# A change to a kernel

A Trainium2 kernel in raw Bass. Each change is traced through the code before it is run; then its result is given, and at the end why.

## The inputs

From the reference program:

~~~python
kernel_name = 'mk_adj_preln_d1_adj_r2_1bc152'
_drawn_inputs = setup_inputs
def setup_inputs(seed: int=0):
    np.random.seed(seed)
    _w = jnp.asarray
    def _rec_inputs():
        import jax
        import jax.numpy as jnp
        _gk = jax.random.key(seed)
        x = -0.0002928 + 1 * jax.random.normal(jax.random.fold_in(_gk, 1), (4096, 256), jnp.float32)
        _w = (1.0 + jnp.arange(4096, dtype=jnp.float32)) ** (-0.5)
        _w = _w / _w.mean()
        _pij = jnp.clip(0.00195312 * _w[:, None] * _w[None, :], 0.0, 1.0)
        _a = jax.random.uniform(jax.random.fold_in(_gk, 2), (4096, 4096)) < _pij
        _a = jnp.logical_or(_a, jnp.swapaxes(_a, -1, -2))
        _a = jnp.logical_or(_a, jnp.eye(4096, dtype=bool))
        _af = _a.astype(jnp.float32)
        _af = _af * jax.random.uniform(jax.random.fold_in(_gk, 3), (4096, 4096), jnp.float32, 0.05, 5.41998)
        adj = _af
        return (x, adj)
    x, adj = _rec_inputs()
    def _L0_gnn_setup():
        import jax, jax.numpy as jnp
        import numpy as np
        N = 4096
        D = 256
        key = jax.random.key(seed)
        ks = jax.random.split(key, 6)
        s = 1.0 / np.sqrt(D)
        return {'x': jax.random.normal(ks[0], (N, D), jnp.float32), 'spatial_encoding': jax.random.normal(ks[1], (N, N), jnp.float32), 'edge_encoding': jax.random.normal(ks[2], (N, N), jnp.float32), 'Wq': jax.random.normal(ks[3], (D, D), jnp.float32) * s, 'bq': jnp.zeros((D,), jnp.float32), 'Wk': jax.random.normal(ks[4], (D, D), jnp.float32) * s, 'bk': jnp.zeros((D,), jnp.float32), 'Wv': jax.random.normal(ks[5], (D, D), jnp.float32) * s, 'bv': jnp.zeros((D,), jnp.float32)}
    _L0_gnn_all = _L0_gnn_setup()
    _L0_gnn_in = {k: v for k, v in _L0_gnn_all.items() if k in ('Wq', 'bq', 'Wk', 'bk', 'Wv', 'bv')}
    del _L0_gnn_all
    return {'x': x, 'adj': adj, 'L0_gnn_Wq': _L0_gnn_in['Wq'], 'L0_gnn_bq': _L0_gnn_in['bq'], 'L0_gnn_Wk': _L0_gnn_in['Wk'], 'L0_gnn_bk': _L0_gnn_in['bk'], 'L0_gnn_Wv': _L0_gnn_in['Wv'], 'L0_gnn_bv': _L0_gnn_in['bv']}
def setup_inputs(seed=0):
    import zlib
    import numpy as np
    out = dict(_drawn_inputs(seed))
    spreads = {'L0_gnn_bq': (0.0, 0.71), 'L0_gnn_bk': (0.0, 0.8), 'L0_gnn_bv': (0.0, 0.1)}
    factors = {}
    for name, (base, spread) in spreads.items():
        noise = np.random.default_rng([zlib.crc32(name.encode()), seed]).standard_normal(out[name].shape)
        drawn = base * np.exp(spread * noise) if base else spread * noise
        out[name] = jnp.asarray(drawn.astype(out[name].dtype))
    for name, factor in factors.items():
        out[name] = (out[name] * factor).astype(out[name].dtype)
    return out
~~~

## The kernel

This version passes the check below.

~~~python
import concourse.bass as bass
from concourse import mybir
from contextlib import ExitStack
def graph_attention_kernel(nc, x_groups, adj_units, w_pack, b_pack, bv, out):
    f32 = mybir.dt.float32
    f32r = mybir.dt.float32r
    ALU = mybir.AluOpType
    ACT = mybir.ActivationFunctionType
    AX = mybir.AxisListType
    P = 128
    D = 256
    DB = D // P
    GROUPS, _, GT, _ = x_groups.shape
    TILES = GROUPS * GT
    BLOCKS, UNITS = adj_units.shape[0], adj_units.shape[1]
    QB = adj_units.shape[4]
    QS = QB // P
    KT = adj_units.shape[3]
    BANK = KT * QB
    STEPS = BLOCKS * UNITS
    LAG = UNITS + 6
    HOLD = (STEPS - 5,)
    WARM = 20
    Q1_GROUP = 3
    SPLIT_PARTS = 4
    PARTS = GROUPS + 1
    XB = 3
    RING = 23
    PB = 3
    FIRST = UNITS
    EPS = 1e-5
    QSCALE = 0.5 * float(D) ** -0.5
    WB = 2 * DB * D + DB * D
    VW = D + 2
    ctx = ExitStack()
    with ctx:
        def sb(name, shape, dt=f32, within=ctx):
            return within.enter_context(nc.sbuf_tensor(name, shape, dt))
        def sem(name):
            return ctx.enter_context(nc.semaphore(name))
        hT = sb("hT", [P, 2, DB, TILES * P], f32r)
        v = sb("v", [P, TILES, D + VW], f32r)
        qhl = sb("qhl", [P, 2, 2, DB, QB], f32r)
        G = sb("G", [P, 2, DB, D], f32r)
        ident = sb("ident", [P, P])
        bv_rows = sb("bv_rows", [P, D])
        acc = sb("acc", [P, BANK])
        row_max = sb("row_max", [P, QS])
        row_shift = sb("row_shift", [P, QS])
        max_rows = sb("max_rows", [P, QS, P])
        m_row = sb("m_row", [P, 2, QB])
        row_terms = sb("row_terms", [P, TILES])
        query_bias = sb("query_bias", [P, DB])
        term_bias = sb("term_bias", [P, 1])
        inv_sum = sb("inv_sum", [P, QS])
        ring_a = sb("ring_a", [P, FIRST, BANK])
        with ExitStack() as early:
            wqk = sb("wqk", [P, 2, 2, DB, D], f32r, early)
            w_all = sb("w_all", [P, WB], f32, early)
        with ExitStack() as later:
            x_third = sb("x_third", [P, GT, D], f32, later)
            sb("between", [P, 3, BANK], f32, later)
            v_full = sb("v_full", [P, 2, 2, D], f32, later)
        ring_b = sb("ring_b", [P, RING - FIRST, BANK])
        with ExitStack() as prelude:
            x_pair = sb("x_pair", [P, 2, GT, D], f32, prelude)
            wv_T = sb("wv_T", [P, 2, DB, VW], f32r, prelude)
            stats = sb("stats", [P, GT, 6], f32, prelude)
            mean_var = sb("mean_var", [P, XB, GT, 2], f32, prelude)
            var_eps = sb("var_eps", [P, GT], f32, prelude)
            minus_mean = sb("minus_mean", [P, GT], f32, prelude)
            minus_half = sb("minus_half", [P, GT], f32, prelude)
            rstd = sb("rstd", [P, XB, GT], f32, prelude)
            offset = sb("offset", [P, XB, GT], f32, prelude)
            bias_cols = sb("bias_cols", [P, 3 * DB], f32, prelude)
            ones = sb("ones", [P, P], f32, prelude)
            bias_products = sb("bias_products", [P, DB], f32, prelude)
        p_hi = sb("p_hi", [P, PB, KT, QB], f32r)
        p_lo = sb("p_lo", [P, PB, KT, QB], f32r)
        x_res = sb("x_res", [P, QS, D])
        ps = ctx.enter_context(nc.psum_tensor("ps", [P, 8, BANK], f32))
        S_BANK, E_BANK, O_BANK, A_BANK, X_BANK = 0, 2, 4, 6, 7
        HT_BANK, V_BANKS = 2, (4, 6)
        wqk_nat = w_all[:, 0:2 * DB * D].rearrange("p (w o i) -> p w o i", w=2, o=DB)
        wv_nat = w_all[:, 2 * DB * D:WB].rearrange("p (i o) -> p i o", i=DB)
        bq_col = bias_cols[:, 0:DB]
        bk_pair = bias_cols[:, DB:3 * DB].rearrange("p (k n) -> p k n", k=DB)
        def slot(s):
            n = s % RING
            return ring_a[:, n, :] if n < FIRST else ring_b[:, n - FIRST, :]
        def slot_tiles(s):
            return slot(s).rearrange("p (k q) -> p k q", k=KT)
        def rows(g):
            return x_third[:, :, :] if g % XB == 2 else x_pair[:, g % XB]
        def part_of(p):
            if p < 2:
                return 0, range(p * GT // 2, (p + 1) * GT // 2)
            return p - 1, range(GT)
        def v_bank(g, pair):
            return V_BANKS[0 if g == GROUPS - 1 else pair]
        def o_bank(b):
            return S_BANK if b == BLOCKS - 1 else O_BANK
        def due(s):
            return None if s in HOLD else s - LAG - sum(h < s for h in HOLD)
        def bank_tiles(n):
            return ps[:, n, :].rearrange("p (k q) -> p k q", k=KT)
        s_w = [sem(f"w{c}_loaded") for c in "qk"]
        s_wv = sem("wv_biases_loaded")
        s_bv = sem("bv_loaded")
        s_bc = sem("bias_columns_loaded")
        s_x0 = [sem(f"x_tile_loaded{j}") for j in range(GT)]
        s_x = [sem(f"x_rows_loaded{b}") for b in range(XB)]
        s_adj = [sem(f"adj_loaded{n}") for n in range(RING)]
        s_xr = sem("x_res_loaded")
        s_out = sem("out_stored")
        s_zero = sem("ident_zeroed")
        s_ident = sem("ident_made")
        s_const = sem("constants_made")
        s_nhi = sem("wq_wk_hi_written")
        s_nlo = sem("wq_wk_lo_written")
        s_whi = sem("wv_hi_written")
        s_wlo = sem("wv_lo_written")
        s_bb = sem("bias_products_ready")
        s_g = sem("G_done")
        s_ghi = sem("G_hi_written")
        s_glo = sem("G_lo_written")
        s_bmm = sem("wq_bk_wk_bq_done")
        s_bqk = sem("bq_bk_done")
        s_term = sem("term_bias_written")
        s_uhi = sem("wq_bk_hi_written")
        s_ulo = sem("wq_bk_lo_written")
        s_stat = sem("bn_stats_done")
        s_mv = sem("mean_var_ready")
        s_ve = sem("var_eps_ready")
        s_rstd = sem("rstd_ready")
        s_mm = sem("minus_mean_ready")
        s_off = sem("offset_ready")
        s_norm = sem("x_normalized")
        s_norm2 = sem("two_x_tiles_normalized")
        s_vfull = sem("v_copied")
        s_ht = sem("h_transposed")
        s_hhi = sem("h_hi_written")
        s_hlo = sem("h_lo_written")
        s_vmm = sem("v_projected")
        s_vhi = sem("v_hi_written")
        s_vlo = sem("v_lo_written")
        s_qmm = sem("q_projected")
        s_qhi = sem("q_hi_written")
        s_qlo = sem("q_lo_written")
        s_score = sem("scores_done")
        s_add = sem("logits_written")
        s_acc = sem("running_max_written")
        s_cols = sem("key_halves_joined")
        s_turn = sem("max_turned")
        s_red = sem("row_max_reduced")
        s_shift = sem("row_max_shifted")
        s_rows = sem("row_max_spread")
        s_bcast = sem("row_max_broadcast")
        s_m = sem("row_max_in_rows")
        s_sub = sem("max_subtracted")
        s_exp = sem("exp_written")
        s_phi = sem("p_hi_written")
        s_plo = sem("p_lo_written")
        s_pv = sem("pv_done")
        s_inv = sem("inv_sum_ready")
        s_xb = sem("x_res_biased")
        s_fin = sem("result_ready")
        s_half = sem("first_query_tile_done")
        s_last = sem("first_query_tile_ready")
        block = ctx.enter_context(nc.Block())
        @block.sync
        def _(sp):
            def load_adj(s):
                if s >= RING:
                    sp.wait_ge(s_exp, s - RING + 1)
                sp.dma_start(slot(s), adj_units[s // UNITS, s % UNITS].rearrange("p k q -> p (k q)"))\
                    .then_inc(s_adj[s % RING], 16)
            def load_x(g):
                if g == 2:
                    sp.wait_ge(s_g, 1)
                if g >= XB:
                    sp.wait_ge(s_ht, DB * (g - XB + 2))
                sp.dma_start(rows(g), x_groups[g]).then_inc(s_x[g % XB], 16)
            def load_x_res(b):
                if b > 0:
                    sp.wait_ge(s_out, 16 * b)
                sp.dma_start(x_res[:, :, :], x_groups[b * QS // GT, :, b * QS % GT:b * QS % GT + QS])\
                    .then_inc(s_xr, 16)
            def store(b):
                sp.wait_ge(s_fin, b + 1)
                sp.dma_start(out[b], x_res[:, :, :]).then_inc(s_out, 16)
            for j in range(GT):
                if j == GT // 2:
                    sp.wait_ge(s_x0[0], 16)
                sp.dma_start(rows(0)[:, j], x_groups[0, :, j]).then_inc(s_x0[j], 16)
            load_x(1)
            sp.dma_start(bv_rows[:, :], bass.AP(bv.tensor, 0, [[0, P], [1, D]])).then_inc(s_bv, 16)
            for s in range(2):
                load_adj(s)
            for g in range(2, GROUPS):
                load_x(g)
                load_adj(2 * g - 2)
                load_adj(2 * g - 1)
            for s in range(2 * GROUPS - 2, FIRST):
                load_adj(s)
            sp.wait_ge(s_glo, 1)
            sp.wait_ge(s_bmm, 1)
            sp.wait_ge(s_ht, DB * (GROUPS - 1))
            for s in range(FIRST, RING - 2):
                load_adj(s)
            sp.wait_ge(s_vlo, 2 * GROUPS)
            for s in range(RING - 2, RING):
                load_adj(s)
            for s in range(RING, STEPS + UNITS):
                if s < STEPS:
                    load_adj(s)
                b, u = (s - RING) // UNITS, (s - RING) % UNITS
                if b >= 1 and u == 2:
                    store(b - 1)
                if u == 4:
                    if b == 0:
                        sp.wait_ge(s_vmm, TILES // 2)
                    load_x_res(b)
            for i in range(QS):
                sp.wait_ge((s_last, s_fin)[i], (1, BLOCKS)[i])
                sp.dma_start(out[BLOCKS - 1, :, i], x_res[:, i]).then_inc(s_out, 16)
            sp.wait_ge(s_out, 16 * (BLOCKS - 1 + QS))
        @block.gpsimd
        def _(pool):
            nc.gpsimd.memset(ident[:, :], 0.0).then_inc(s_zero, 1)
            pool.wait_ge(s_zero, 1)
            nc.gpsimd.affine_select(out=ident[:, :], in_=ident[:, :], compare_op=ALU.not_equal, fill=1.0,
                                    base=0, pattern=[[-1, P]], channel_multiplier=1).then_inc(s_ident, 1)
            nc.gpsimd.memset(minus_half[:, :], -0.5)
            nc.gpsimd.memset(ones[:, :], 1.0)
            nc.gpsimd.memset(v[:, :, D:VW].bitcast(f32), 1.0).then_inc(s_const, 1)
            pool.wait_ge(s_const, 1)
            def make_rstd(p):
                g, tiles = part_of(p)
                at = slice(tiles[0], tiles[-1] + 1)
                pool.wait_ge(s_mv, p + 1)
                nc.gpsimd.tensor_scalar(var_eps[:, at], mean_var[:, g % XB, at, 1], EPS, 1.0, ALU.add, ALU.mult)\
                    .then_inc(s_ve, 1)
                pool.wait_ge(s_ve, p + 1)
                nc.gpsimd.tensor_tensor(rstd[:, g % XB, at], var_eps[:, at], minus_half[:, at], ALU.pow)\
                    .then_inc(s_rstd, 1)
                if p > 0:
                    pool.wait_ge(s_off, p)
                nc.gpsimd.tensor_scalar(minus_mean[:, at], mean_var[:, g % XB, at, 0], -1.0, 0.0, ALU.mult, ALU.add)\
                    .then_inc(s_mm, 1)
                pool.wait_ge(s_mm, p + 1)
                pool.wait_ge(s_rstd, p + 1)
                nc.gpsimd.tensor_tensor(offset[:, g % XB, at], minus_mean[:, at], rstd[:, g % XB, at], ALU.mult)\
                    .then_inc(s_off, 1)
            def v_lo(g, pair):
                pool.wait_ge(s_vhi, 2 * g + pair + 1)
                t = GT * g + 2 * pair
                nc.gpsimd.tensor_tensor(v[:, t:t + 2, VW:VW + D], v_full[:, pair], v[:, t:t + 2, 0:D].bitcast(f32),
                                        ALU.subtract).then_inc(s_vlo, 1)
            for p in range(XB + 1):
                make_rstd(p)
            for g in range(GROUPS):
                v_lo(g, 0)
                v_lo(g, 1)
                if g + XB < GROUPS:
                    make_rstd(g + XB + 1)
            pool.wait_ge(s_bv, 16)
            for w in range(STEPS):
                b, u = w // UNITS, w % UNITS
                if u == 0:
                    pool.wait_ge(s_m, b + 1)
                m = m_row[:, b % 2].rearrange("p (one q) -> p one q", one=1).broadcast_to([P, KT, QB])
                nc.gpsimd.tensor_tensor(slot_tiles(w), slot_tiles(w), m, ALU.subtract).then_inc(s_sub, 1)
                if u == UNITS - 4:
                    pool.wait_ge(s_xr, 16 * (b + 1))
                    at = bv_rows[:, :].rearrange("p (one d) -> p one d", one=1).broadcast_to([P, QS, D])
                    nc.gpsimd.tensor_tensor(x_res[:, :, :], x_res[:, :, :], at, ALU.add).then_inc(s_xb, 1)
        @block.tensor
        def _(pe):
            pe.wait_ge(s_ident, 1)
            for _ in range(WARM):
                nc.tensor.transpose(ps[:, X_BANK, 0:P], ident[:, :], ident[:, :])
            def transpose_h(p):
                g, tiles = part_of(p)
                if p != 1 and p < SPLIT_PARTS:
                    pe.wait_ge(s_norm2, max(p, 1))
                if p > 0:
                    pe.wait_ge(s_norm, p)
                    pe.wait_ge(s_hlo, p)
                for ib in range(DB):
                    for j in tiles:
                        last = nc.tensor.transpose(ps[:, HT_BANK + ib, j * P:(j + 1) * P],
                                                   rows(g)[:, j, ib * P:(ib + 1) * P], ident[:, :])
                    last.then_inc(s_ht, 1)
            def split_product(dst, lhs, rhs):
                n = 0
                for ib in range(DB):
                    for a, c in ((0, 0), (1, 0), (0, 1)):
                        last = nc.tensor.matmul(dst, lhs(a, ib), rhs(c, ib), start=(n == 0), stop=(n == 3 * DB - 1))
                        n += 1
                return last
            def multiply_weights():
                pe.wait_ge(s_nhi, 2)
                for a, c in ((0, 0), (0, 1), (1, 0)):
                    if (a, c) == (0, 1):
                        pe.wait_ge(s_nlo, 2)
                    for m in range(DB):
                        for ob in range(DB):
                            last = nc.tensor.matmul(ps[:, V_BANKS[1] + m, 0:D], wqk[:, 0, a, ob, m * P:(m + 1) * P],
                                                    wqk[:, 1, c, ob, :], start=(a + c + ob == 0),
                                                    stop=(a == 1 and ob == DB - 1))
                last.then_inc(s_g, 1)
            def multiply_biases():
                pe.wait_ge(s_bc, 16)
                for m in range(DB):
                    for ob in range(DB):
                        nc.tensor.matmul(ps[:, V_BANKS[0], 2 * DB + m:2 * DB + m + 1],
                                         wqk_nat[:, 1, ob, m * P:(m + 1) * P],
                                         bq_col[:, ob:ob + 1], start=(ob == 0), stop=(ob == DB - 1))
                for m in range(DB):
                    for ob in range(DB):
                        last = nc.tensor.matmul(ps[:, V_BANKS[0], 2 * m:2 * m + 2],
                                                wqk_nat[:, 0, ob, m * P:(m + 1) * P],
                                                bk_pair[:, ob, :], start=(ob == 0), stop=(ob == DB - 1))
                last.then_inc(s_bmm, 1)
            def multiply_bias_pair():
                pe.wait_ge(s_bb, 1)
                pe.wait_ge(s_const, 1)
                for ob in range(DB):
                    last = nc.tensor.matmul(ps[:, V_BANKS[1], 0:1], ones[:, :],
                                            bias_products[:, ob:ob + 1], start=(ob == 0), stop=(ob == DB - 1))
                last.then_inc(s_bqk, 1)
            def project_q(b):
                if b >= 2:
                    pe.wait_ge(s_red, b - 1)
                for ob in range(DB):
                    last = split_product(ps[:, X_BANK, ob * QB:(ob + 1) * QB],
                                         lambda a, ib: G[:, a, ib, ob * P:(ob + 1) * P],
                                         lambda a, ib: hT[:, a, ib, b * QB:(b + 1) * QB])
                last.then_inc(s_qmm, 1)
            def project_v(g, pair):
                if g > 0:
                    pe.wait_ge(s_vhi, 2 * g + pair if v_bank(g, pair) != V_BANKS[pair] else 2 * (g - 1) + pair + 1)
                for n in range(2):
                    t = GT * g + 2 * pair + n
                    last = split_product(ps[:, v_bank(g, pair) + n, 0:VW],
                                         lambda a, ib: hT[:, a, ib, t * P:(t + 1) * P],
                                         lambda c, ib: wv_T[:, c, ib, :])
                last.then_inc(s_vmm, 1)
            def scores(s):
                b, u = s // UNITS, s % UNITS
                if u == 0:
                    pe.wait_ge(s_qlo, b + 1)
                if s >= 2:
                    pe.wait_ge(s_add, s - 1)
                for k in range(KT):
                    at = (KT * u + k) * P
                    last = split_product(ps[:, S_BANK + s % 2, k * QB:(k + 1) * QB],
                                         lambda a, ib: hT[:, a, ib, at:at + P],
                                         lambda c, ib: qhl[:, b % 2, c, ib, :])
                last.then_inc(s_score, 1)
            def turn_max(b):
                pe.wait_ge(s_cols, b + 1)
                if b == 0:
                    pe.wait_ge(s_vhi, 2 * GROUPS - 2)
                if b + 1 < BLOCKS:
                    pe.wait_ge(s_qlo, b + 2)
                for i in range(QS):
                    last = nc.tensor.transpose(ps[:, X_BANK, i * P:(i + 1) * P], max_rows[:, i, :],
                                               ident[:, :])
                last.then_inc(s_turn, 1)
            def spread_max(b):
                pe.wait_ge(s_rows, b + 1)
                for i in range(QS):
                    last = nc.tensor.transpose(ps[:, X_BANK, i * P:(i + 1) * P], max_rows[:, i, :], ident[:, :])
                last.then_inc(s_bcast, 1)
            def weigh_values(w):
                b, u = w // UNITS, w % UNITS
                if w == 0:
                    pe.wait_ge(s_vlo, 2 * GROUPS)
                if u == 0 and b == BLOCKS - 1:
                    pe.wait_ge(s_add, STEPS)
                elif u == 0 and b > 0:
                    pe.wait_ge(s_fin, b)
                pe.wait_ge(s_plo, w + 1)
                for i in range(QS):
                    for k in range(KT):
                        n = KT * u + k
                        hi = p_hi[:, w % PB, k, i * P:(i + 1) * P]
                        lo = p_lo[:, w % PB, k, i * P:(i + 1) * P]
                        at = o_bank(b) + i
                        nc.tensor.matmul(ps[:, at, 0:VW], hi, v[:, n, 0:VW], start=(n == 0), stop=False)
                        nc.tensor.matmul(ps[:, at, 0:VW], lo, v[:, n, 0:VW], start=False, stop=False)
                        last = nc.tensor.matmul(ps[:, at, 0:D], hi, v[:, n, VW:VW + D], start=False,
                                                stop=(n == TILES - 1))
                    if w == STEPS - 1 and i == 0:
                        last.then_inc(s_half, 1)
                last.then_inc(s_pv, 1)
            multiply_weights()
            transpose_h(0)
            multiply_biases()
            pe.wait_ge(s_glo, 1)
            pe.wait_ge(s_hlo, 1)
            project_q(0)
            multiply_bias_pair()
            transpose_h(1)
            pe.wait_ge(s_ulo, 1)
            project_v(0, 0)
            scores(0)
            transpose_h(2)
            pe.wait_ge(s_term, 1)
            project_v(0, 1)
            scores(1)
            for g in range(1, GROUPS):
                if g + 1 < GROUPS:
                    transpose_h(g + 2)
                pe.wait_ge(s_hlo, g + 2)
                project_v(g, 0)
                scores(2 * g)
                if g == Q1_GROUP:
                    pe.wait_ge(s_vhi, 2 * g)
                    project_q(1)
                    scores(2 * g + 1)
                    pe.wait_ge(s_qlo, 2)
                    project_v(g, 1)
                elif g + 1 < GROUPS:
                    project_v(g, 1)
                    scores(2 * g + 1)
            scores(FIRST - 1)
            for s in range(FIRST, STEPS + LAG + len(HOLD)):
                b, u = s // UNITS, s % UNITS
                if s < STEPS:
                    scores(s)
                if s == FIRST:
                    project_v(GROUPS - 1, 1)
                if u == 0 and b <= BLOCKS:
                    turn_max(b - 1)
                if u == 1 and b <= BLOCKS:
                    spread_max(b - 1)
                if u == UNITS // 2 and b + 1 < BLOCKS:
                    project_q(b + 1)
                if s not in HOLD and due(s) >= 0:
                    weigh_values(due(s))
        @block.scalar
        def _(act):
            for w in range(2):
                nc.scalar.dma_start(w_all[:, w * DB * D:(w + 1) * DB * D], w_pack[:, w * DB * D:(w + 1) * DB * D])\
                    .then_inc(s_w[w], 16)
            nc.scalar.dma_start(w_all[:, 2 * DB * D:], w_pack[:, 2 * DB * D:WB]).then_inc(s_wv, 16)
            nc.scalar.dma_start(bias_cols[:, :], b_pack).then_inc(s_bc, 16)
            for w in range(2):
                act.wait_ge(s_w[w], 16)
                nc.scalar.copy(wqk[:, w, 0], wqk_nat[:, w]).then_inc(s_nhi, 1)
            def h_hi(p):
                g, tiles = part_of(p)
                act.wait_ge(s_ht, DB * p + DB)
                nc.scalar.activation(hT[:, 0, :, (g * GT + tiles[0]) * P:(g * GT + tiles[-1] + 1) * P],
                                     ps[:, HT_BANK:HT_BANK + DB, tiles[0] * P:(tiles[-1] + 1) * P],
                                     ACT.Relu).then_inc(s_hhi, 1)
            def normalize(p):
                g, tiles = part_of(p)
                if 1 < p < SPLIT_PARTS:
                    tiles = tiles[GT // 2:]
                act.wait_ge(s_off, p + 1)
                for j in tiles:
                    last = nc.scalar.activation(rows(g)[:, j], rows(g)[:, j], ACT.Identity,
                                                bias=offset[:, g % XB, j:j + 1], scale=rstd[:, g % XB, j:j + 1])
                last.then_inc(s_norm, 1)
            def q_hi(b):
                act.wait_ge(s_qmm, b + 1)
                if b >= 2:
                    act.wait_ge(s_score, UNITS * (b - 1))
                for ob in range(DB):
                    nc.scalar.activation(qhl[:, b % 2, 0, ob, :], ps[:, X_BANK, ob * QB:(ob + 1) * QB], ACT.Identity,
                                         bias=query_bias[:, ob:ob + 1]).then_inc(s_qhi, 1)
            def v_hi(g, pair):
                act.wait_ge(s_vmm, 2 * g + pair + 1)
                if g > 0:
                    act.wait_ge(s_vlo, 2 * (g - 1) + pair + 1)
                t = GT * g + 2 * pair
                at = ps[:, v_bank(g, pair):v_bank(g, pair) + 2, :]
                nc.scalar.copy(v_full[:, pair], at[:, :, 0:D])
                nc.scalar.copy(v[:, t:t + 2, 0:D], at[:, :, 0:D])
                nc.scalar.activation(row_terms[:, t:t + 2], at[:, :, D], ACT.Identity, bias=term_bias[:, :],
                                     scale=QSCALE).then_inc(s_vhi, 1)
            act.wait_ge(s_wv, 16)
            nc.scalar.copy(wv_T[:, 0, :, 0:D], wv_nat).then_inc(s_whi, 1)
            act.wait_ge(s_g, 1)
            nc.scalar.mul(G[:, 0], ps[:, V_BANKS[1]:V_BANKS[1] + DB, 0:D], QSCALE).then_inc(s_ghi, 1)
            h_hi(0)
            act.wait_ge(s_bmm, 1)
            nc.scalar.mul(query_bias[:, :], ps[:, V_BANKS[0], 2 * DB:3 * DB], QSCALE)
            nc.scalar.copy(wv_T[:, 0, :, D:VW], ps[:, V_BANKS[0], 0:2 * DB].rearrange("p (i n) -> p i n", n=2))\
                .then_inc(s_uhi, 1)
            act.wait_ge(s_uhi, 1)
            normalize(1)
            q_hi(0)
            act.wait_ge(s_bqk, 1)
            nc.scalar.mul(term_bias[:, :], ps[:, V_BANKS[1], 0:1], QSCALE).then_inc(s_term, 1)
            h_hi(1)
            normalize(2)
            act.wait_ge(s_wlo, 1)
            act.wait_ge(s_term, 1)
            v_hi(0, 0)
            h_hi(2)
            v_hi(0, 1)
            normalize(3)
            for g in range(1, GROUPS):
                if g + 1 < GROUPS:
                    h_hi(g + 2)
                v_hi(g, 0)
                if g == Q1_GROUP:
                    q_hi(1)
                if g + 2 < GROUPS:
                    normalize(g + 3)
                v_hi(g, 1)
            def exponential(w):
                act.wait_ge(s_sub, w + 1)
                if w >= 2:
                    act.wait_ge(s_plo, w - 1)
                nc.scalar.activation(ps[:, E_BANK + w % 2, :], slot(w), ACT.Exp, scale=2.0).then_inc(s_exp, 1)
            def write_p_hi(w):
                act.wait_ge(s_exp, w + 1)
                if w >= PB:
                    act.wait_ge(s_pv, w - PB + 1)
                nc.scalar.copy(p_hi[:, w % PB], bank_tiles(E_BANK + w % 2)).then_inc(s_phi, 1)
            def keep_max(b):
                act.wait_ge(s_bcast, b + 1)
                nc.scalar.copy(m_row[:, b % 2], ps[:, X_BANK, 0:QB]).then_inc(s_m, 1)
            for s in range(FIRST, STEPS + LAG + len(HOLD)):
                b, u = s // UNITS, s % UNITS
                if s not in HOLD and 0 <= due(s) + 1 < STEPS:
                    write_p_hi(due(s) + 1)
                if u == 1 and b <= BLOCKS:
                    keep_max(b - 1)
                if s not in HOLD and 0 <= due(s) + 2 < STEPS:
                    exponential(due(s) + 2)
                if u == UNITS // 2 and b + 1 < BLOCKS:
                    q_hi(b + 1)
        @block.vector
        def _(dve):
            def tile_stats(g, j):
                if g == 0:
                    dve.wait_ge(s_x0[j], 16)
                elif j == 0:
                    dve.wait_ge(s_mv, g + 1)
                    dve.wait_ge(s_x[g % XB], 16 * (g // XB + (1 if g % XB else 0)))
                nc.vector.bn_stats(stats[:, j], rows(g)[:, j]).then_inc(s_stat, 1)
            def part_stats(p):
                g, tiles = part_of(p)
                dve.wait_ge(s_stat, GT * g + tiles[-1] + 1)
                for j in tiles:
                    last = nc.vector.bn_aggr(mean_var[:, g % XB, j], stats[:, j])
                last.then_inc(s_mv, 1)
            def normalize(p):
                g, tiles = part_of(p)
                dve.wait_ge(s_rstd, p + 1)
                for j in tiles[:GT // 2]:
                    last = nc.vector.tensor_scalar(rows(g)[:, j], rows(g)[:, j], mean_var[:, g % XB, j, 0:1],
                                                   rstd[:, g % XB, j:j + 1], ALU.subtract, ALU.mult)
                last.then_inc(s_norm2, 1)
            def h_lo(p):
                g, tiles = part_of(p)
                dve.wait_ge(s_hhi, p + 1)
                hi, lo = (hT[:, a, :, (g * GT + tiles[0]) * P:(g * GT + tiles[-1] + 1) * P] for a in range(2))
                nc.vector.scalar_tensor_tensor(lo, ps[:, HT_BANK:HT_BANK + DB, tiles[0] * P:(tiles[-1] + 1) * P], 0.0,
                                               hi.bitcast(f32), ALU.max, ALU.subtract).then_inc(s_hlo, 1)
            def q_lo(b):
                dve.wait_ge(s_qhi, DB * b + DB)
                for ob in range(DB):
                    last = nc.vector.scalar_tensor_tensor(qhl[:, b % 2, 1, ob, :],
                                                          ps[:, X_BANK, ob * QB:(ob + 1) * QB],
                                                          query_bias[:, ob:ob + 1], qhl[:, b % 2, 0, ob, :].bitcast(f32),
                                                          ALU.add, ALU.subtract)
                last.then_inc(s_qlo, 1)
            def add_adj(s):
                dve.wait_ge(s_score, s + 1)
                dve.wait_ge(s_adj[s % RING], 16 * (s // RING + 1))
                nc.vector.tensor_tensor(slot(s), ps[:, S_BANK + s % 2, :], slot(s), ALU.add).then_inc(s_add, 1)
            def running_max(s):
                b, u = s // UNITS, s % UNITS
                if u == 0:
                    return
                dve.wait_ge(s_add, s + 1)
                kept = acc[:, :] if b == 0 else ps[:, A_BANK, :]
                first = slot(s - 1) if u == 1 else kept
                to = acc[:, :] if u == UNITS - 1 else kept
                last = nc.vector.tensor_tensor(to, first, slot(s), ALU.max)
                if u == UNITS - 1:
                    last.then_inc(s_acc, 1)
                    dve.wait_ge(s_acc, b + 1)
                    if b > 0:
                        dve.wait_ge(s_bcast, b)
                    halves = acc[:, :].rearrange("p (k i n) -> p k i n", k=KT, i=QS)
                    nc.vector.tensor_tensor(max_rows[:, :, :], halves[:, 0], halves[:, 1], ALU.max)\
                        .then_inc(s_cols, 1)
            def reduce_max(b):
                dve.wait_ge(s_turn, b + 1)
                nc.vector.tensor_reduce(out=row_max[:, :], in_=ps[:, X_BANK, 0:QB].rearrange("p (i k) -> p i k", i=QS),
                                        axis=AX.X, op=ALU.max).then_inc(s_red, 1)
                term = row_terms[:, QS * b:QS * b + QS]
                dve.wait_ge(s_red, b + 1)
                nc.vector.tensor_tensor(row_shift[:, :], row_max[:, :], term, ALU.add).then_inc(s_shift, 1)
                dve.wait_ge(s_shift, b + 1)
                wide = [a.rearrange("p (i one) -> p i one", one=1).broadcast_to([P, QS, P])
                        for a in (row_shift[:, :], term)]
                nc.vector.tensor_tensor(max_rows[:, :, :], wide[0], wide[1], ALU.subtract).then_inc(s_rows, 1)
            def write_p_lo(w):
                dve.wait_ge(s_phi, w + 1)
                nc.vector.tensor_tensor(p_lo[:, w % PB], bank_tiles(E_BANK + w % 2), p_hi[:, w % PB].bitcast(f32),
                                        ALU.subtract).then_inc(s_plo, 1)
            def finish(b):
                dve.wait_ge(s_pv, UNITS * (b + 1))
                nc.vector.reciprocal(inv_sum[:, :], ps[:, O_BANK:O_BANK + QS, D]).then_inc(s_inv, 1)
                dve.wait_ge(s_inv, b + 1)
                dve.wait_ge(s_xb, b + 1)
                for i in range(QS):
                    last = nc.vector.scalar_tensor_tensor(x_res[:, i], ps[:, O_BANK + i, 0:D], inv_sum[:, i:i + 1],
                                                          x_res[:, i], ALU.mult, ALU.add)
                last.then_inc(s_fin, 1)
            def finish_last():
                dve.wait_ge(s_xb, BLOCKS)
                for i in range(QS):
                    dve.wait_ge((s_half, s_pv)[i], (1, STEPS)[i])
                    at = o_bank(BLOCKS - 1) + i
                    nc.vector.reciprocal(inv_sum[:, i:i + 1], ps[:, at, D:D + 1]).then_inc(s_inv, 1)
                    dve.wait_ge(s_inv, BLOCKS + i)
                    nc.vector.scalar_tensor_tensor(x_res[:, i], ps[:, at, 0:D], inv_sum[:, i:i + 1], x_res[:, i],
                                                   ALU.mult, ALU.add).then_inc((s_last, s_fin)[i], 1)
            for j in range(GT // 2):
                tile_stats(0, j)
            part_stats(0)
            for w in range(2):
                dve.wait_ge(s_nhi, w + 1)
                nc.vector.tensor_tensor(wqk[:, w, 1], wqk_nat[:, w], wqk[:, w, 0].bitcast(f32),
                                        ALU.subtract).then_inc(s_nlo, 1)
            dve.wait_ge(s_bc, 16)
            nc.vector.tensor_tensor(bias_products[:, :], bq_col, bk_pair[:, :, 0], ALU.mult).then_inc(s_bb, 1)
            dve.wait_ge(s_whi, 1)
            nc.vector.tensor_tensor(wv_T[:, 1, :, 0:D], wv_nat, wv_T[:, 0, :, 0:D].bitcast(f32),
                                    ALU.subtract).then_inc(s_wlo, 1)
            normalize(0)
            for j in range(GT // 2, GT):
                tile_stats(0, j)
            part_stats(1)
            dve.wait_ge(s_ghi, 1)
            nc.vector.scalar_tensor_tensor(G[:, 1], ps[:, V_BANKS[1]:V_BANKS[1] + DB, 0:D], QSCALE,
                                           G[:, 0].bitcast(f32), ALU.mult, ALU.subtract).then_inc(s_glo, 1)
            h_lo(0)
            for j in range(GT):
                tile_stats(1, j)
            part_stats(2)
            dve.wait_ge(s_uhi, 1)
            nc.vector.tensor_tensor(wv_T[:, 1, :, D:VW], ps[:, V_BANKS[0], 0:2 * DB].rearrange("p (i n) -> p i n", n=2),
                                    wv_T[:, 0, :, D:VW].bitcast(f32), ALU.subtract).then_inc(s_ulo, 1)
            q_lo(0)
            h_lo(1)
            normalize(2)
            for j in range(GT):
                tile_stats(2, j)
            part_stats(3)
            h_lo(2)
            normalize(3)
            add_adj(0)
            for j in range(GT):
                tile_stats(3, j)
            part_stats(4)
            for g in range(1, GROUPS):
                if g + 1 < GROUPS:
                    h_lo(g + 2)
                add_adj(2 * g - 1)
                if g + XB < GROUPS:
                    for j in range(GT):
                        tile_stats(g + XB, j)
                running_max(2 * g - 1)
                if g + XB < GROUPS:
                    part_stats(g + XB + 1)
                if g == Q1_GROUP:
                    q_lo(1)
                add_adj(2 * g)
                running_max(2 * g)
            add_adj(FIRST - 1)
            for s in range(FIRST, STEPS + LAG + len(HOLD) + 1):
                b, u = s // UNITS, s % UNITS
                if s not in HOLD and 0 < due(s) < STEPS and due(s) % UNITS == 0:
                    finish(due(s) // UNITS - 1)
                if s - 1 < STEPS:
                    running_max(s - 1)
                if u == 1 and b <= BLOCKS:
                    reduce_max(b - 1)
                if s not in HOLD and 0 <= due(s) + 1 < STEPS:
                    write_p_lo(due(s) + 1)
                if s < STEPS:
                    add_adj(s)
                if u == UNITS // 2 and b + 1 < BLOCKS:
                    q_lo(b + 1)
            finish_last()
def kernel(**inputs):
    import numpy as np
    import concourse.bacc as bacc
    from concourse.bass_utils import run_bass_kernel_spmd
    P, QB, KT, GT = 128, 256, 2, 4
    x = np.asarray(inputs["x"])
    adj = np.asarray(inputs["adj"])
    n, d = x.shape
    wq, wk, wv = (np.asarray(inputs[f"L0_gnn_W{c}"]) for c in "qkv")
    bq, bk, bv = (np.asarray(inputs[f"L0_gnn_b{c}"]) for c in "qkv")
    def halves(a):
        return a.reshape(d // P, P, -1).transpose(1, 0, 2).reshape(P, -1)
    pad = np.zeros((P, d // P, 2), np.float32)
    pad[:, :, 0] = bk.reshape(d // P, P).T
    arrays = {
        "in_x": np.ascontiguousarray(x.reshape(-1, GT, P, d).transpose(0, 2, 1, 3)),
        "in_adj": np.ascontiguousarray(
            adj.reshape(n // QB, QB, n // (KT * P), KT, P).transpose(0, 2, 4, 3, 1)),
        "in_w": np.ascontiguousarray(np.concatenate(
            [halves(wq), halves(wk), halves(wv.T)], axis=1)),
        "in_b": np.ascontiguousarray(np.concatenate([bq.reshape(d // P, P).T, pad.reshape(P, -1)], axis=1)),
        "in_bv": np.ascontiguousarray(bv),
    }
    nc = bacc.Bacc("TRN2", target_bir_lowering=False, num_devices=1)
    args = [nc.dram_tensor(k, a.shape, mybir.dt.from_np(a.dtype), kind="ExternalInput").ap()
            for k, a in arrays.items()]
    out = nc.dram_tensor("out", [n // QB, P, QB // P, d], mybir.dt.float32, kind="ExternalOutput").ap()
    graph_attention_kernel(nc, *args, out)
    result = run_bass_kernel_spmd(nc, [arrays], core_ids=[0])
    return result.results[0]["out"].transpose(0, 2, 1, 3).reshape(n, d)
~~~

## The check

Each version is built for the chip and then run in the instruction-level simulator with its race detector on. The run must end, and the outputs must be finite and agree with the reference within bounds. A version can fail by a data race, a semaphore race, a deadlock, NaN or inf, wrong values, a read of memory that it has not written, or a refusal by the build. The simulator fills memory that was never written with NaN and refuses most reads of bytes that still belong to an earlier tile. The race detector takes semaphore waits and drains, with what follows from them, as order. Queue order serves between TensorE's matmuls and transposes, except in the row-tile case below; on another engine it does not order a compute instruction's write after an earlier compute instruction's read, whatever the distance. It also counts as data races, when nothing orders them, two engines on one PSUM bank and 32-partition quadrant, reads included; two matmuls from different row tiles of one tiling mode into one bank and quadrant; and two Pool instructions in which different Q7 cores both read or both write the same 16 partitions, the cores being counted from each operand's start partition. A wait on an engine's compute instruction covers its earlier compute instructions. Most reads of SBUF or PSUM bytes last written under another tensor's name are refused, padding included.

## Change 1, to the kernel above

~~~diff
--- before.py
+++ after.py
@@ -19,7 +19,7 @@
     BANK = KT * QB
     STEPS = BLOCKS * UNITS
     LAG = UNITS + 6
-    HOLD = (STEPS - 5,)
+    HOLD = (STEPS - 5, STEPS - 3, STEPS - 2, STEPS - 1)
     WARM = 20
     Q1_GROUP = 3
     SPLIT_PARTS = 4
@@ -32,6 +32,9 @@
     QSCALE = 0.5 * float(D) ** -0.5
     WB = 2 * DB * D + DB * D
     VW = D + 2
+    EARLY_GROUPS = 5
+    TURNED = (0,)
+    term_spill = [nc.dram_tensor(f"term_spill{n}", [TILES, P], f32, kind="Internal").ap() for n in range(2)]
     ctx = ExitStack()
     with ctx:
         def sb(name, shape, dt=f32, within=ctx):
@@ -48,8 +51,11 @@
         row_max = sb("row_max", [P, QS])
         row_shift = sb("row_shift", [P, QS])
         max_rows = sb("max_rows", [P, QS, P])
-        m_row = sb("m_row", [P, 2, QB])
-        row_terms = sb("row_terms", [P, TILES])
+        m_row = sb("m_row", [P, QB])
+        term_row = sb("term_row", [P, QB])
+        row_terms = sb("row_terms", [P, 2, TILES])
+        terms_turned = sb("terms_turned", [P, 2, TILES])
+        primed = sb("primed", [P, 4])
         query_bias = sb("query_bias", [P, DB])
         term_bias = sb("term_bias", [P, 1])
         inv_sum = sb("inv_sum", [P, QS])
@@ -100,6 +106,10 @@
             return V_BANKS[0 if g == GROUPS - 1 else pair]
         def o_bank(b):
             return S_BANK if b == BLOCKS - 1 else O_BANK
+        def early_terms(b):
+            return QS * b < GT * EARLY_GROUPS
+        def over_pe(b):
+            return sum(t < b for t in TURNED)
         def due(s):
             return None if s in HOLD else s - LAG - sum(h < s for h in HOLD)
         def bank_tiles(n):
@@ -151,6 +161,14 @@
         s_add = sem("logits_written")
         s_acc = sem("running_max_written")
         s_cols = sem("key_halves_joined")
+        s_tz = sem("row_terms_zeroed")
+        s_tturn = sem("row_terms_turned")
+        s_tst = [sem(f"row_terms_spilled{n}") for n in range(2)]
+        s_tin = sem("term_row_loaded")
+        s_prime = sem("all_reduce_primed")
+        s_max = sem("max_over_partitions")
+        s_mt = sem("term_row_added")
+        s_mrow = sem("term_row_taken_off")
         s_turn = sem("max_turned")
         s_red = sem("row_max_reduced")
         s_shift = sem("row_max_shifted")
@@ -181,6 +199,17 @@
                 if g >= XB:
                     sp.wait_ge(s_ht, DB * (g - XB + 2))
                 sp.dma_start(rows(g), x_groups[g]).then_inc(s_x[g % XB], 16)
+            def spill_terms(n):
+                sp.wait_ge(s_tturn, n + 1)
+                for c in range(P // 32):
+                    sp.dma_start(term_spill[n][:, 32 * c:32 * c + 32], terms_turned[32 * c:32 * c + 32, n])\
+                        .then_inc(s_tst[n], 16)
+            def load_terms(b):
+                n = 0 if early_terms(b) else 1
+                sp.wait_ge(s_tst[n], 16 * (P // 32))
+                if b - over_pe(b) > 0:
+                    sp.wait_ge(s_mrow, b - over_pe(b))
+                sp.dma_start(term_row[:, :], bass.AP(term_spill[n].tensor, b * QB, [[0, P], [1, QB]])).then_inc(s_tin, 16)
             def load_x_res(b):
                 if b > 0:
                     sp.wait_ge(s_out, 16 * b)
@@ -208,6 +237,8 @@
             sp.wait_ge(s_ht, DB * (GROUPS - 1))
             for s in range(FIRST, RING - 2):
                 load_adj(s)
+            spill_terms(0)
+            spill_terms(1)
             sp.wait_ge(s_vlo, 2 * GROUPS)
             for s in range(RING - 2, RING):
                 load_adj(s)
@@ -217,6 +248,8 @@
                 b, u = (s - RING) // UNITS, (s - RING) % UNITS
                 if b >= 1 and u == 2:
                     store(b - 1)
+                if u == 1 and b + 1 < BLOCKS and b + 1 not in TURNED:
+                    load_terms(b + 1)
                 if u == 4:
                     if b == 0:
                         sp.wait_ge(s_vmm, TILES // 2)
@@ -233,6 +266,7 @@
                                     base=0, pattern=[[-1, P]], channel_multiplier=1).then_inc(s_ident, 1)
             nc.gpsimd.memset(minus_half[:, :], -0.5)
             nc.gpsimd.memset(ones[:, :], 1.0)
+            nc.gpsimd.memset(row_terms[:, :, :], 0.0).then_inc(s_tz, 1)
             nc.gpsimd.memset(v[:, :, D:VW].bitcast(f32), 1.0).then_inc(s_const, 1)
             pool.wait_ge(s_const, 1)
             def make_rstd(p):
@@ -264,12 +298,28 @@
                 v_lo(g, 1)
                 if g + XB < GROUPS:
                     make_rstd(g + XB + 1)
+            def maximum(b):
+                n = b - over_pe(b) + 1
+                if n == 1:
+                    nc.gpsimd.partition_all_reduce(primed[:, :], minus_half[:, :], P, bass.bass_isa.ReduceOp.max)\
+                        .then_inc(s_prime, 1)
+                pool.wait_ge(s_cols, b + 1)
+                pool.wait_ge(s_sub, UNITS * b)
+                nc.gpsimd.partition_all_reduce(m_row[:, :], max_rows.ap().rearrange("p i n -> p (i n)"), P, bass.bass_isa.ReduceOp.max).then_inc(s_max, 1)
+                pool.wait_ge(s_max, n)
+                pool.wait_ge(s_tin, 16 * n)
+                nc.gpsimd.tensor_tensor(m_row[:, :], m_row[:, :], term_row[:, :], ALU.add).then_inc(s_mt, 1)
+                pool.wait_ge(s_mt, n)
+                nc.gpsimd.tensor_tensor(m_row[:, :], m_row[:, :], term_row[:, :], ALU.subtract).then_inc(s_mrow, 1)
+                pool.wait_ge(s_mrow, n)
             pool.wait_ge(s_bv, 16)
             for w in range(STEPS):
                 b, u = w // UNITS, w % UNITS
-                if u == 0:
-                    pool.wait_ge(s_m, b + 1)
-                m = m_row[:, b % 2].rearrange("p (one q) -> p one q", one=1).broadcast_to([P, KT, QB])
+                if u == 0 and b in TURNED:
+                    pool.wait_ge(s_m, over_pe(b) + 1)
+                elif u == 0:
+                    maximum(b)
+                m = m_row[:, :].rearrange("p (one q) -> p one q", one=1).broadcast_to([P, KT, QB])
                 nc.gpsimd.tensor_tensor(slot_tiles(w), slot_tiles(w), m, ALU.subtract).then_inc(s_sub, 1)
                 if u == UNITS - 4:
                     pool.wait_ge(s_xr, 16 * (b + 1))
@@ -331,8 +381,8 @@
                                             bias_products[:, ob:ob + 1], start=(ob == 0), stop=(ob == DB - 1))
                 last.then_inc(s_bqk, 1)
             def project_q(b):
-                if b >= 2:
-                    pe.wait_ge(s_red, b - 1)
+                if b == 2:
+                    pe.wait_ge(s_m, 1)
                 for ob in range(DB):
                     last = split_product(ps[:, X_BANK, ob * QB:(ob + 1) * QB],
                                          lambda a, ib: G[:, a, ib, ob * P:(ob + 1) * P],
@@ -370,7 +420,7 @@
                                                ident[:, :])
                 last.then_inc(s_turn, 1)
             def spread_max(b):
-                pe.wait_ge(s_rows, b + 1)
+                pe.wait_ge(s_rows, over_pe(b) + 1)
                 for i in range(QS):
                     last = nc.tensor.transpose(ps[:, X_BANK, i * P:(i + 1) * P], max_rows[:, i, :], ident[:, :])
                 last.then_inc(s_bcast, 1)
@@ -433,9 +483,9 @@
                     scores(s)
                 if s == FIRST:
                     project_v(GROUPS - 1, 1)
-                if u == 0 and b <= BLOCKS:
+                if u == 0 and b - 1 in TURNED:
                     turn_max(b - 1)
-                if u == 1 and b <= BLOCKS:
+                if u == 1 and b - 1 in TURNED:
                     spread_max(b - 1)
                 if u == UNITS // 2 and b + 1 < BLOCKS:
                     project_q(b + 1)
@@ -478,10 +528,12 @@
                 if g > 0:
                     act.wait_ge(s_vlo, 2 * (g - 1) + pair + 1)
                 t = GT * g + 2 * pair
+                if t == 0:
+                    act.wait_ge(s_tz, 1)
                 at = ps[:, v_bank(g, pair):v_bank(g, pair) + 2, :]
                 nc.scalar.copy(v_full[:, pair], at[:, :, 0:D])
                 nc.scalar.copy(v[:, t:t + 2, 0:D], at[:, :, 0:D])
-                nc.scalar.activation(row_terms[:, t:t + 2], at[:, :, D], ACT.Identity, bias=term_bias[:, :],
+                nc.scalar.activation(row_terms[:, 0 if g < EARLY_GROUPS else 1, t:t + 2], at[:, :, D], ACT.Identity, bias=term_bias[:, :],
                                      scale=QSCALE).then_inc(s_vhi, 1)
             act.wait_ge(s_wv, 16)
             nc.scalar.copy(wv_T[:, 0, :, 0:D], wv_nat).then_inc(s_whi, 1)
@@ -525,13 +577,15 @@
                     act.wait_ge(s_pv, w - PB + 1)
                 nc.scalar.copy(p_hi[:, w % PB], bank_tiles(E_BANK + w % 2)).then_inc(s_phi, 1)
             def keep_max(b):
-                act.wait_ge(s_bcast, b + 1)
-                nc.scalar.copy(m_row[:, b % 2], ps[:, X_BANK, 0:QB]).then_inc(s_m, 1)
+                act.wait_ge(s_bcast, over_pe(b) + 1)
+                if b > 0:
+                    act.wait_ge(s_sub, UNITS * b)
+                nc.scalar.copy(m_row[:, :], ps[:, X_BANK, 0:QB]).then_inc(s_m, 1)
             for s in range(FIRST, STEPS + LAG + len(HOLD)):
                 b, u = s // UNITS, s % UNITS
                 if s not in HOLD and 0 <= due(s) + 1 < STEPS:
                     write_p_hi(due(s) + 1)
-                if u == 1 and b <= BLOCKS:
+                if u == 1 and b - 1 in TURNED:
                     keep_max(b - 1)
                 if s not in HOLD and 0 <= due(s) + 2 < STEPS:
                     exponential(due(s) + 2)
@@ -589,22 +643,28 @@
                 if u == UNITS - 1:
                     last.then_inc(s_acc, 1)
                     dve.wait_ge(s_acc, b + 1)
-                    if b > 0:
-                        dve.wait_ge(s_bcast, b)
+                    if b == 1:
+                        dve.wait_ge(s_bcast, 1)
+                    elif b > 1:
+                        dve.wait_ge(s_max, b - over_pe(b))
                     halves = acc[:, :].rearrange("p (k i n) -> p k i n", k=KT, i=QS)
                     nc.vector.tensor_tensor(max_rows[:, :, :], halves[:, 0], halves[:, 1], ALU.max)\
                         .then_inc(s_cols, 1)
             def reduce_max(b):
-                dve.wait_ge(s_turn, b + 1)
+                n = over_pe(b) + 1
+                dve.wait_ge(s_turn, n)
                 nc.vector.tensor_reduce(out=row_max[:, :], in_=ps[:, X_BANK, 0:QB].rearrange("p (i k) -> p i k", i=QS),
                                         axis=AX.X, op=ALU.max).then_inc(s_red, 1)
-                term = row_terms[:, QS * b:QS * b + QS]
-                dve.wait_ge(s_red, b + 1)
+                term = row_terms[:, 0 if early_terms(b) else 1, QS * b:QS * b + QS]
+                dve.wait_ge(s_red, n)
                 nc.vector.tensor_tensor(row_shift[:, :], row_max[:, :], term, ALU.add).then_inc(s_shift, 1)
-                dve.wait_ge(s_shift, b + 1)
+                dve.wait_ge(s_shift, n)
                 wide = [a.rearrange("p (i one) -> p i one", one=1).broadcast_to([P, QS, P])
                         for a in (row_shift[:, :], term)]
                 nc.vector.tensor_tensor(max_rows[:, :, :], wide[0], wide[1], ALU.subtract).then_inc(s_rows, 1)
+            def turn_terms(n, groups):
+                dve.wait_ge(s_vhi, 2 * groups)
+                nc.vector.transpose(terms_turned[:, n], row_terms[:, n]).then_inc(s_tturn, 1)
             def write_p_lo(w):
                 dve.wait_ge(s_phi, w + 1)
                 nc.vector.tensor_tensor(p_lo[:, w % PB], bank_tiles(E_BANK + w % 2), p_hi[:, w % PB].bitcast(f32),
@@ -679,6 +739,8 @@
                     q_lo(1)
                 add_adj(2 * g)
                 running_max(2 * g)
+                if g == EARLY_GROUPS:
+                    turn_terms(0, EARLY_GROUPS)
             add_adj(FIRST - 1)
             for s in range(FIRST, STEPS + LAG + len(HOLD) + 1):
                 b, u = s // UNITS, s % UNITS
@@ -686,8 +748,10 @@
                     finish(due(s) // UNITS - 1)
                 if s - 1 < STEPS:
                     running_max(s - 1)
-                if u == 1 and b <= BLOCKS:
+                if u == 1 and b - 1 in TURNED:
                     reduce_max(b - 1)
+                if s == FIRST + 3:
+                    turn_terms(1, GROUPS)
                 if s not in HOLD and 0 <= due(s) + 1 < STEPS:
                     write_p_lo(due(s) + 1)
                 if s < STEPS:
~~~

### Trace

1. Hunks in order.
 - HOLD grows to (251, 253, 254, 255).
 - New EARLY_GROUPS=5, TURNED=(0,), two DRAM `term_spill` buffers.
 - SBUF: `m_row` loses its second buffer; `term_row`, `terms_turned`, `primed` are new; `row_terms` gains a second copy.
 - Helpers `early_terms`, `over_pe`; ten new semaphores.
 - SP: `spill_terms`, `load_terms`.
 - Pool: memset of `row_terms`, `maximum(b)` with two `partition_all_reduce` calls.
 - PE: `project_q`, `turn_max`, `spread_max` restricted to block 0.
 - ACT: `s_tz` wait, `row_terms` index, `keep_max` for block 0 only.
 - DVE: `max_rows` guards, `reduce_max`, `turn_terms`.

2. Numbers: BLOCKS=16, UNITS=16, STEPS=256, LAG=22, RING=23, FIRST=16, TILES=32. `due(252)`=229, `due(256)`=230, `due(281)`=255; the loop ends at 281, so no unit is lost.

3. Does the wider HOLD deadlock? `load_adj(255)` needs `s_exp` ≥ 233, from exp(232), issued by ACT at s=256. Before it come write_p_hi(231) (`s_exp` 232 and `s_pv` 229, both from s≤252 work) and then `s_plo` ≥ 231, from write_p_lo(230) at DVE s=252. ACT does not wait for add_adj(255), so the chain moves.

4. Space, per partition. hT 65536, v 65792, qhl 8192, G 4096, ident 512, bv_rows 1024, acc 2048, max_rows 1024, m_row plus term_row 2048, row_terms 256, terms_turned 256, primed 16, five small tensors 36, ring_a 32768, ring_b 14336, and p_hi, p_lo, x_res 14336. Sum 212276; padding the small tensors to 32 bytes gives about 212416. The Trainium skill puts usable SBUF near 208 KiB = 212992. It fits, but only because `early`, `later` and `prelude` are freed and reused.

5. `row_terms`: Pool zeroes both copies and raises `s_tz`; ACT's v_hi(0,0) waits for it. Groups 0-4 write copy 0, groups 5-7 copy 1. turn_terms(0,5) waits `s_vhi` ≥ 10, exactly v_hi(4,1), while later writes go to copy 1. turn_terms(1,8) waits 16. Unfilled columns hold zero, not NaN.

6. Is the transpose laid out correctly? By the Trainium skill the VectorE transpose works in independent 32×32 blocks. Thus terms_turned[32c+t, n, p] = row_terms[32c+p, n, t], and `term_spill[n][:, 32c:32c+32]` receives row t, columns 32c+p: tile-major, matching offset b*QB. Copy 0 serves b<10, tiles 0 to 19. Correct.

7. `load_terms(b)`: four spills bring `s_tst[n]` to 64, and the load waits for all 64. Loads occur at s=24, 40, …, 248 for b=1..15. The second waits `s_mrow` ≥ 1, so `term_row` is not overwritten early, and `s_tin` 16n stays exact.

8. X_BANK after removing the `s_red` wait: project_q(2) at s=24 waits `s_m` ≥ 1, after keep_max(0). For project_q(3) at s=40, scores(32) already waited `s_qlo` ≥ 3, so q_lo(2) and q_hi(2) are finished. Each later block has the same line.

9. `max_rows`: block 1's write waits `s_bcast` 1; block 2 waits `s_max` 1, which maximum(1) raises. `m_row`: maximum waits `s_sub` ≥ 16b before overwriting it, and block 0's subtractions wait `s_m`. Ordered. The add and subtract of the term repeat the old rounding.

10. Now `primed`. For b=1, over_pe(1)=1, so n=1, and the first line executed is `partition_all_reduce(primed[:, :], minus_half[:, :], ...)`, at w=16. Who last wrote the bytes of `minus_half`? It belongs to `prelude`. Offsets there: x_pair 0-8192, wv_T to 12320, stats to 12416, mean_var to 12512, then var_eps, minus_mean and minus_half, the last at 12544 (12576 if padded to 32).

11. The tensors placed over the freed prelude are p_hi 0-6144, p_lo 6144-12288, x_res 12288-14336. So minus_half lies inside x_res, about element 64 of its first row. By step 4, keeping prelude apart would need another 13200 bytes, which do not exist, so the overlap is real.

12. Has x_res been written by w=16? At w=12 (u = UNITS-4) Pool executes `pool.wait_ge(s_xr, 16)` and then writes all of x_res with `bv_rows` added. That precedes w=16 on the same queue. The load itself, load_x_res(0) at s=27, is complete by then. So at w=16 the bytes under `minus_half` were last written under the name x_res, on every schedule. The memset of minus_half happened once, at the start, and nothing rewrites it. The read is refused, although the value in `primed` is never used.

13. Is that read also unordered? Between the w=12 write and the priming, Pool waits on neither `s_xb` nor `s_sub`. DVE's finish(0) also writes x_res, after `s_pv` ≥ 16, with nothing ordering it against the priming read. So a data race sits on the same bytes. The stale-name read needs no timing at all.

14. Remaining: the real all_reduce waits `s_cols` ≥ b+1 and writes `m_row` from partition 0; its users wait `s_max`, `s_mt` and `s_mrow`. No further fault appears.

15. Weighing: prelude, the block-0 max path and the HOLD change should run. At Pool's w=16 the priming instruction reads `minus_half`, whose bytes x_res has owned since load_x_res(0). A refused read is expected first; a race report on the same access is the rival outcome.

Verdict before the run: it reads memory that it has not written, or goes out of bounds (chance of passing: 6 in 100).

### Result

The version failed with a data race.

~~~text
RaceCondition: Single-core race (core 0)
READ(minus_half) without proper synchronization with prior op WRITE(x_res) which is Pool instruction #77, but this READ is only synchronized with Pool instructions through #68.
Prior Instruction I-825 :  PL TensorTensor wait:S[x_res_loaded]>=16 out=[dt.float32@x_res_set:[[512, 128], [1, 512]]] in=[dt.float32@x_res_set:[[512, 128], [1, 512]], dt.float32@bv_rows_set:[[256, 128], [0, 2], [1, 256]]] op=AluOpType.add  update:S[x_res_biased]++1
Current Instruction I-829 :  PL PartitionAllReduce out=[dt.float32@primed_set:[[4, 128], [1, 4]]] in=[dt.float32@minus_half_set:[[4, 128], [1, 4]]] isa_opcode=240 verify=True op_name=PartitionAllReduce _channels=128 _reduce_op=ReduceOp.max  update:S[all_reduce_primed]++1
~~~

## Trying a fix

Step 13 found this race. I-829, the priming read of `minus_half`, is synchronized with Pool only through #68, while I-825, Pool #77, is the `x_res` plus `bv_rows` write over the freed prelude bytes. The priming input must be persistent; `ident` is, and `s_const` covers its writes.

~~~diff
--- before.py
+++ after.py
@@ -302,5 +302,5 @@
                 n = b - over_pe(b) + 1
                 if n == 1:
-                    nc.gpsimd.partition_all_reduce(primed[:, :], minus_half[:, :], P, bass.bass_isa.ReduceOp.max)\
+                    nc.gpsimd.partition_all_reduce(primed[:, :], ident[:, 0:4], P, bass.bass_isa.ReduceOp.max)\
                         .then_inc(s_prime, 1)
                 pool.wait_ge(s_cols, b + 1)
~~~

`ident` shares no bytes with `x_res`, is never rewritten after `affine_select`, and Pool's wait on `s_const` orders that write before the priming read. TensorE only reads it. No semaphore count, wait or space total changes. Two risks remain: the four-column slice has a row step of 128 that the reduction may not accept, and the real reductions, term round trips and final HOLD schedule were hidden behind the first fault. Their counts recount correctly, so a pass is likely. Chance of passing: 86 in 100.

The patched version passed the check.

The run confirms that the priming read was the fault and that the rest of the change holds under the check; the patched version was not run on a chip. The patch cures the fault and gives up nothing. "The priming input must be persistent" is too strong: the call on `minus_half` could also stand right after `pool.wait_ge(s_const, 1)`, before `x_res` takes those bytes.

## Why change 1 failed

By the check, queue order on Pool does not order a read after an earlier write; a wait or drain has to. Before the change, `minus_half` was last read in `make_rstd`, and SP's `sp.wait_ge(s_vlo, 2 * GROUPS)` stands before the first load of `x_res`.

On a chip, the Trainium skill's GPSIMD Engine Reference says that consecutive Pool instructions are no barrier between Q7 cores, so `primed` could receive stale or mixed bytes. No printed line reads `primed`, so the output would likely be unharmed (not run).

The trace in hindsight. Steps 10 to 12 reached the right pair, and step 13 named the missing waits. The false move is step 12's "The read is refused", with step 15 then ranking the refused read first. It assumed that the stale-name check is met before the order check on one access. Step 13's last line, that the stale-name read needs no timing, is true, but it does not set that read apart: the race was equally certain on every schedule, since the printed Pool code has no wait between the w=12 add and the priming call. No printed line gives precedence to either check, so the ranking lacked support.

Step 13 also calls finish(0) unordered against the read, which is false. finish(0) is DVE work at s=38, since `due(38)`=16. At s=37 DVE has already run write_p_lo(16), which waits `s_phi` ≥ 17; that copy waits `s_exp` ≥ 17, and exp(16) waits `s_sub` ≥ 17, which Pool raises after the priming call. The message names only the Pool add.

Step 1 miscounts: the diff adds nine semaphores, not ten. It also has project_q restricted to block 0, but project_q still runs for every block, and only its wait is narrowed. Step 14's "No further fault appears" agrees with the pass of the patched version.

To carry over. When a change adds a late read of a tensor from a freed scope, find which live tensor now covers its bytes and whether a wait separates its last write from the read; on Pool, program order alone does not. A wait alone would not mend most such reads: the bytes would still be those last written under the other tensor's name, and the check refuses most reads of such bytes. A read that is both unordered and of reused bytes may be reported as the race.
